# A change to a kernel

A Trainium2 kernel in Tile for eight cores. Each change is traced through the code before it is run; then its result is given, and at the end why.

## The inputs

From the reference program:

~~~python
kernel_name = 'mk_conv_preact_d1_conv_nchw512_483e7f'
_drawn_inputs = setup_float32
def setup_float32(seed: int = 0):
    np.random.seed(seed)
    _w = jnp.asarray
    def _rec_inputs():
        import jax
        import jax.numpy as jnp
        _gk = jax.random.key(0)
        x = -0.0006322 + 1.001 * jax.random.normal(jax.random.fold_in(_gk, 1), (2, 512, 53, 53), jnp.float32)
        return x
    x = _rec_inputs()
    def _L0_conv_setup():
        import jax, jax.numpy as jnp
        import numpy as np
        B, C, H, W = (2, 512, 53, 53)
        N_HEADS = 8
        D_HEAD = C // N_HEADS
        key = jax.random.key(0)
        k1, k2, k3, k4 = jax.random.split(key, 4)
        scale = D_HEAD ** (-0.5)
        return {'x': jax.random.normal(k1, (B, C, H, W), dtype=jnp.float32), 'w_in': jax.random.normal(k2, (3 * C, C), dtype=jnp.float32) * 0.02, 'pos_h': jax.random.normal(k3, (H, D_HEAD), dtype=jnp.float32) * scale, 'pos_w': jax.random.normal(k4, (W, D_HEAD), dtype=jnp.float32) * scale}
    _L0_conv_all = _L0_conv_setup()
    _L0_conv_in = {k: v for k, v in _L0_conv_all.items() if k in ('w_in', 'pos_h', 'pos_w', )}
    del _L0_conv_all
    return {
        "x": x,
        "L0_conv_w_in": _L0_conv_in["w_in"],
        "L0_conv_pos_h": _L0_conv_in["pos_h"],
        "L0_conv_pos_w": _L0_conv_in["pos_w"],
    }
def setup_float32(seed=0):
    import zlib
    import numpy as np
    out = dict(_drawn_inputs(seed))
    spreads = {}
    factors = {'L0_conv_pos_h': 8.0, 'L0_conv_pos_w': 8.0}
    for name, (base, spread) in spreads.items():
        noise = np.random.default_rng([zlib.crc32(name.encode()), seed]).standard_normal(out[name].shape)
        drawn = base * np.exp(spread * noise) if base else spread * noise
        out[name] = jnp.asarray(drawn.astype(out[name].dtype))
    for name, factor in factors.items():
        out[name] = (out[name] * factor).astype(out[name].dtype)
    return out
def setup_inputs():
    return {k: jnp.asarray(v).astype(jnp.bfloat16) for k, v in setup_float32(0).items()}
~~~

## The kernel

This version passes the check below.

~~~python
import concourse.bass as bass
from concourse import mybir
FP32 = mybir.dt.float32
BF16 = mybir.dt.bfloat16
ALU = mybir.AluOpType
ACTF = mybir.ActivationFunctionType
ET = mybir.EngineType
HW = 2809
HWP = 2816
NJ = 22
IB = [(0, 512), (512, 512), (1024, 512), (1536, 512), (2048, 505), (2553, 256)]
CH = [(0, 512), (512, 512), (1024, 512), (1536, 512), (2048, 512), (2560, 256)]
SHIFT = 44.0
DV = 1864
WARM = 6
def input_shard_spec():
    return {"x": ("core_a", None, None, None)}
def kernel(tc, ins, outs):
    nc = tc.nc
    x, w_in, pos_h, pos_w = ins["x"], ins["L0_conv_w_in"], ins["L0_conv_pos_h"], ins["L0_conv_pos_w"]
    out = outs[0]
    pid = nc.partition_id()
    xv = x[:, :, :, :].rearrange("b (t p) h w -> p (b t) (h w)", p=128)
    outv = out[:, :, :, :].rearrange("b (t p) h w -> p (b t) (h w)", p=128)
    hp = pid % 4
    with (
        tc.tile_pool(name="const", bufs=1) as cp,
        tc.tile_pool(name="big", bufs=1) as big,
        tc.tile_pool(name="ptile", bufs=28) as pp,
        tc.tile_pool(name="psum_s", bufs=12) as sp,
        tc.tile_pool(name="fin", bufs=1) as fin,
        tc.tile_pool(name="pss", bufs=2, space=bass.MemoryType.PSUM) as pss,
        tc.tile_pool(name="psb", bufs=1, space=bass.MemoryType.PSUM) as psb,
    ):
        evs = [big.tile([128, 8, n], BF16, name=f"ev{k}") for k, (_, n) in enumerate(IB)]
        r2 = cp.tile([128, 8, 2], FP32, name="r2")
        xt = big.tile([128, 4, HWP], BF16, name="xt")
        xo = big.tile([128, HW], BF16, name="xo")
        wr = big.tile([128, 3, 512], BF16, name="wr")
        ph = cp.tile([53, 2, 64], BF16, name="ph")
        pw = cp.tile([53, 2, 64], BF16, name="pw")
        ident = cp.tile([128, 128], BF16, name="ident")
        gB = cp.tile([128, 128], FP32, name="gB")
        epst = cp.tile([128, 1], FP32, name="epst")
        vaug = big.tile([128, NJ, 2, 64], BF16, name="vaug")
        ones = cp.tile([128, 2, 64], BF16, name="ones")
        wT = big.tile([128, 4, 384], BF16, name="wT")
        wS = big.tile([128, 4, 384], BF16, name="wS")
        embT = big.tile([128, HWP], FP32, name="embT")
        phT = cp.tile([128, 53], FP32, name="phT")
        pwT = cp.tile([128, 53], FP32, name="pwT")
        qT = big.tile([128, HWP], BF16, name="qT")
        kT = big.tile([128, HWP], BF16, name="kT")
        bqv = cp.tile([128, 2], FP32, name="bqv")
        scr = big.tile([128, 1152], BF16, name="scr")
        def B(i, shape, dt, name):
            return psb.tile(shape, dt, name=name, tag=f"b{i}")
        with tc.collective(replica_groups=[list(range(8))], shared_outs=[e[:] for e in evs] + [r2[:]], sems=7) as cc, \
                tc.manual_schedule(engines={ET.PE, ET.DVE, ET.Activation, ET.Pool}):
            nc.scalar.preload_act_table_set("natural_log_exp_and_others")
            nc.scalar.dma_start(out=ph[:], in_=pos_h[:, :].unsqueeze(1).broadcast_to([53, 2, 64]))
            nc.scalar.dma_start(out=pw[:], in_=pos_w[:, :].unsqueeze(1).broadcast_to([53, 2, 64]))
            nc.sync.dma_start(out=xo[:, 0:DV], in_=xv[:, bass.ds(hp, 1), 0:DV])
            nc.sync.dma_start(out=xo[:, DV:HW], in_=xv[:, bass.ds(hp, 1), DV:HW])
            for g in (1, 0, 2):
                nc.sync.dma_start(out=wr[:, g, :], in_=w_in[bass.ds(hp * 128 + g * 512, 128), :])
            nc.sync.dma_start(out=xt[:, :, 0:512], in_=xv[:, :, 0:512])
            nc.vector.memset(ident[:], 1.0)
            nc.vector.memset(gB[:], DV / (16.0 * HW))
            nc.vector.memset(epst[:], 1e-5)
            nc.vector.memset(ones[:], 1.0)
            nc.vector.memset(embT[:, HW:HWP], 0.0)
            nc.gpsimd.affine_select(out=ident[:], in_=ident[:], compare_op=ALU.is_equal, fill=0.0, base=0,
                                    pattern=[[-1, 128]], channel_multiplier=1)
            gBv = gB[:].rearrange("p (a b) -> p a b", b=16)
            nc.gpsimd.affine_select(out=gBv, in_=gBv, compare_op=ALU.is_ge, fill=0.0, base=0,
                                    pattern=[[-16, 8], [0, 16]], channel_multiplier=1)
            nc.gpsimd.affine_select(out=gBv, in_=gBv, compare_op=ALU.is_ge, fill=0.0, base=15,
                                    pattern=[[16, 8], [0, 16]], channel_multiplier=-1)
            nc.gpsimd.affine_select(out=ones[:, 1, :], in_=ones[:, 1, :], compare_op=ALU.is_ge, fill=0.0,
                                    base=HW - 128 * (NJ - 1) - 1, pattern=[[0, 64]], channel_multiplier=-1)
            for i, (src, dst) in enumerate(((ph, phT), (pw, pwT))):
                pt2 = B(i, [128, 1024], BF16, "ptp")
                nc.tensor.transpose(pt2[:, 0:53], src[:].rearrange("p a b -> p (a b)"), ident[0:53, 0:53])
                nc.scalar.activation(dst[:], pt2[:, 0:53], ACTF.Copy, scale=0.125)
            def emb_rows(r0, rn):
                nc.gpsimd.tensor_tensor(
                    out=embT[:, r0 * 53:(r0 + rn) * 53].rearrange("p (a b) -> p a b", b=53),
                    in0=phT[:, r0:r0 + rn].unsqueeze(2).broadcast_to([128, rn, 53]),
                    in1=pwT[:].unsqueeze(1).broadcast_to([128, rn, 53]), op=ALU.add)
            emb_rows(0, 10)
            emb_rows(10, 22)
            bst = cp.tile([128, 4, 6], FP32, name="bst")
            mv = cp.tile([128, 2], FP32, name="mv")
            asum = cp.tile([128, 2], FP32, name="asum")
            gst = cp.tile([128, 2], FP32, name="gst")
            mr = cp.tile([128, 2], FP32, name="mr")
            nv = cp.tile([128, 1], FP32, name="nv")
            rm = cp.tile([128, 4, 2], FP32, name="rm")
            mb = cp.tile([128, 4], BF16, name="mb")
            q4 = DV // 4
            for ci in range(4):
                nc.vector.bn_stats(bst[:, ci, :], xo[:, ci * q4:(ci + 1) * q4])
            nc.scalar.activation(scr[:, 0:HW - DV], xo[:, DV:HW], ACTF.Identity, scale=1.0 / DV, accum_out=asum[:, 0:1])
            nc.scalar.activation(scr[:, 0:HW - DV], xo[:, DV:HW], ACTF.Square, scale=DV ** -0.5, accum_out=asum[:, 1:2])
            nc.vector.bn_aggr(mv[:], bst[:].rearrange("p a b -> p (a b)"))
            nc.vector.scalar_tensor_tensor(out=mv[:, 1:2], in0=mv[:, 0:1], scalar=mv[:, 0:1], in1=mv[:, 1:2],
                                           op0=ALU.mult, op1=ALU.add)
            for c0, cn in ((512, 1024), (1536, HW - 1536)):
                nc.scalar.dma_start(out=xt[:, :, c0:c0 + cn], in_=xv[:, :, c0:c0 + cn])
            wtp = []
            for g in (1, 0, 2):
                pt = B(g, [128, 2, 4, 128], BF16, "wtp")
                for t in range(4):
                    nc.tensor.transpose(pt[:, 0, t, :], wr[:, g, t * 128:(t + 1) * 128], ident[:])
                wtp.append((g, pt))
            gp = B(3, [128, 512], FP32, "gp")
            nc.tensor.matmul(gp[:, 0:2], lhsT=gB[:], rhs=mv[:], start=True, stop=False)
            nc.tensor.matmul(gp[:, 0:2], lhsT=gB[:], rhs=asum[:], start=False, stop=True)
            nc.vector.tensor_copy(gst[:], gp[:, 0:2])
            nc.vector.scalar_tensor_tensor(out=nv[:], in0=gst[:, 0:1], scalar=gst[:, 0:1], in1=gst[:, 1:2],
                                           op0=ALU.mult, op1=ALU.subtract)
            nc.scalar.activation(nv[:], nv[:], ACTF.Ln, scale=-1.0, bias=epst[:])
            nc.scalar.activation(mr[:, 1:2], nv[:], ACTF.Exp, scale=-0.5)
            nc.vector.tensor_copy(mr[:, 0:1], gst[:, 0:1])
            inc = cc.remote_dma_broadcast_einops(r2[:], mr[:], remote_sem=cc.sems[6], repeat="R p f -> S p R f")
            cc.wait_inc(cc.sems[6], inc, acquire=[r2[:]])
            for g, pt in wtp:
                nc.vector.tensor_copy(wT[:, :, g * 128:(g + 1) * 128], pt[:, 0, :, :])
            wu = pss.tile([128, 2, 512], FP32, name="S")
            for _ in range(WARM):
                nc.tensor.matmul(wu[:, 0, :], lhsT=ident[:], rhs=xt[:, 0, 0:512], start=True, stop=True)
            nc.gpsimd.tensor_copy(rm[:], r2[:, bass.ds((pid // 4) * 4, 4), :])
            emb_rows(32, 21)
            nc.gpsimd.memset(xt[:, :, HW:HWP], 0.0)
            for t in range(4):
                if t == 3:
                    nc.scalar.activation(wS[:, t, 0:256], wT[:, t, 0:256], ACTF.Copy, scale=rm[:, t, 1:2])
                else:
                    nc.vector.tensor_scalar(wS[:, t, 0:256], wT[:, t, 0:256], rm[:, t, 1:2], None, op0=ALU.mult)
            nc.vector.tensor_scalar(mb[:], rm[:, :, 0], -1.0, None, op0=ALU.mult)
            nc.scalar.activation(wS[:, 3, 256:384], wT[:, 3, 256:384], ACTF.Copy, scale=rm[:, 3, 1:2])
            def mm_q(qp, c0, cn):
                for t in range(4):
                    nc.tensor.matmul(qp, lhsT=wS[:, t, 0:128], rhs=xt[:, t, c0:c0 + cn], start=(t == 0), stop=(t == 3))
            def mm_k(kp, c0, cn):
                for t in range(4):
                    nc.tensor.matmul(kp, lhsT=wS[:, t, 128:256], rhs=xt[:, t, c0:c0 + cn], start=(t == 0), stop=(t == 3))
            def ev_k(kp, c0, cn):
                nc.vector.scalar_tensor_tensor(out=kT[:, c0:c0 + cn], in0=kp, scalar=8.0, in1=embT[:, c0:c0 + cn],
                                               op0=ALU.mult, op1=ALU.add)
            def bias(bp, col, w0):
                for t in range(4):
                    nc.tensor.matmul(bp[:, 0:1], lhsT=wS[:, t, w0:w0 + 128], rhs=mb[:, t:t + 1], start=(t == 0), stop=(t == 3))
                nc.vector.tensor_copy(bqv[:, col:col + 1], bp[:, 0:1])
            def proj_q(c, b):
                c0, cn = CH[c]
                qp = B(b, [128, 512], FP32, "qp")
                mm_q(qp[:, 0:cn], c0, cn)
                nc.vector.tensor_scalar(qT[:, c0:c0 + cn], qp[:, 0:cn], bqv[:, 0:1], None, op0=ALU.add)
            def proj_k(c, b):
                c0, cn = CH[c]
                kp = B(b, [128, 512], FP32, "kp")
                mm_k(kp[:, 0:cn], c0, cn)
                ev_k(kp[:, 0:cn], c0, cn)
            def proj_v(c, b):
                vp = B(b, [128, 4, 128], FP32, "vp")
                n = min(4, NJ - 4 * c)
                for jj in range(n):
                    j = 4 * c + jj
                    for t in range(4):
                        nc.tensor.matmul(vp[:, jj, :], lhsT=xt[:, t, j * 128:(j + 1) * 128], rhs=wS[:, t, 256:384],
                                         start=(t == 0), stop=(t == 3))
                nc.vector.tensor_copy(vaug[:, c * 4:c * 4 + n, :, :],
                                      vp[:, 0:n, :].rearrange("p a (h d) -> p a h d", h=2))
            steps = []
            for k, (i0, n) in enumerate(IB):
                per = 2 if n == 256 else 1
                for j0 in range(0, NJ, per):
                    steps.append((k, j0, per))
            nst = len(steps)
            def paired(s):
                k, j0, per = steps[s]
                return (j0 // per) % 2 == 1 and j0 < NJ - 2
            Pt, St, acc, lac = {}, {}, {}, {}
            def emit_S(s):
                k, j0, per = steps[s]
                i0, n = IB[k]
                S = pss.tile([128, 2, 512], FP32, name="S")
                for jj in range(per):
                    j = j0 + jj
                    for c in range(2):
                        for h in range(2):
                            o = slice(64 * h, 64 * h + 64)
                            nc.tensor.matmul(S[64 * c:64 * c + 64, h, jj * n:jj * n + n],
                                             lhsT=kT[o, j * 128 + 64 * c:j * 128 + 64 * c + 64],
                                             rhs=qT[o, i0:i0 + n], start=True, stop=True)
                P = pp.tile([128, 2, 512], BF16, name="P")
                nc.scalar.activation(P[:, :, 0:per * n], S[:, :, 0:per * n], ACTF.Exp, bias=-SHIFT)
                Pt[s] = P
            def emit_sum(s):
                k, j0, per = steps[s]
                m = IB[k][1] * per
                t = sp.tile([128, 2, 512], BF16, name="ps")
                nc.vector.tensor_tensor(out=t[:, :, 0:m], in0=Pt[s - 1][:, :, 0:m], in1=Pt[s][:, :, 0:m], op=ALU.add)
                St[s] = t
            def emit_av(s):
                k, j0, per = steps[s]
                n = IB[k][1]
                if j0 == 0:
                    acc[k] = B(2 * (k % 2), [128, 512], FP32, "acc")
                for jj in range(per):
                    j = j0 + jj
                    for h in range(2):
                        nc.tensor.matmul(acc[k][64 * h:64 * h + 64, 0:n], lhsT=vaug[:, j, h, :],
                                         rhs=Pt[s][:, h, jj * n:jj * n + n], start=(j == 0), stop=(j == NJ - 1))
            def emit_l(s):
                k, j0, per = steps[s]
                n = IB[k][1]
                single = not paired(s)
                src = Pt[s] if single else St[s]
                if k not in lac:
                    lac[k] = B(2 * (k % 2) + 1, [128, 512], FP32, "lac")
                    first = True
                else:
                    first = False
                for u in range(per):
                    end = single and j0 + u == NJ - 1
                    for h in range(2):
                        nc.tensor.matmul(lac[k][64 * h:64 * h + 64, 0:n], lhsT=ones[:, 1 if end else 0, :],
                                         rhs=src[:, h, u * n:u * n + n], start=(first and u == 0), stop=end)
            def fin_tasks(k):
                i0, n = IB[k]
                lastb = k == len(IB) - 1
                o = fin.tile([128, 512], FP32, name="o")
                rc = fin.tile([128, 512], FP32, name="rc")
                res = fin.tile([128, 512], BF16, name="res")
                def rec(a, b):
                    nc.vector.reciprocal(rc[:, a:b], lac[k][:, a:b])
                def mul():
                    nc.vector.tensor_tensor(out=o[:, 0:n], in0=acc[k][:, 0:n], in1=rc[:, 0:n], op=ALU.mult)
                def send():
                    eng = nc.vector
                    eng.scalar_tensor_tensor(out=res[:, 0:n], in0=o[:, 0:n], scalar=bqv[:, 1:2], in1=xo[:, i0:i0 + n],
                                             op0=ALU.add, op1=ALU.add)
                    ev = evs[k]
                    inc = cc.remote_dma_broadcast_einops(ev[:], res[:, 0:n], remote_sem=cc.sems[k], repeat="R p f -> S p R f")
                    cc.wait_inc(cc.sems[k], inc, acquire=[ev[:]])
                    nc.sync.dma_start(out=outv[:, :, i0:i0 + n], in_=ev[:])
                if lastb:
                    h = n // 2
                    def rec_last():
                        nc.scalar.activation(rc[:, h:n], lac[k][:, h:n], ACTF.Ln)
                        nc.scalar.activation(rc[:, h:n], rc[:, h:n], ACTF.Exp, scale=-1.0)
                        rec(0, h)
                    return [(0.85, rec_last), (0.35, mul), (0.35, send)]
                t = [(0.45, lambda a=a: rec(a, min(a + 64, n))) for a in range(0, n, 64)]
                return t + [(0.6, mul), (0.6, send)]
            kp = B(0, [128, 512], FP32, "kp")
            mm_k(kp[:, 0:256], 0, 256)
            ev_k(kp[:, 0:256], 0, 256)
            bias(B(3, [128, 512], FP32, "bp"), 0, 0)
            qp = B(1, [128, 512], FP32, "qp")
            mm_q(qp[:, 0:512], 0, 512)
            nc.scalar.activation(qT[:, 256:512], qp[:, 256:512], ACTF.Identity, bias=bqv[:, 0:1])
            nc.vector.tensor_scalar(qT[:, 0:256], qp[:, 0:256], bqv[:, 0:1], None, op0=ALU.add)
            kp = B(2, [128, 512], FP32, "kp")
            mm_k(kp[:, 0:256], 256, 256)
            emit_S(0)
            ev_k(kp[:, 0:256], 256, 256)
            emit_S(1)
            for t in range(3):
                nc.vector.tensor_scalar(wS[:, t, 256:384], wT[:, t, 256:384], rm[:, t, 1:2], None, op0=ALU.mult)
            SC, EX = 0.265, 0.904
            tm = {"pe": 0.0, "dve": 0.0}
            te = {0: EX, 1: 2 * EX}
            vready = {}
            bq = [3, 0, 1, 2]
            cnt = [0]
            cur = [-1]
            def free_bank():
                cnt[0] += 1
                if cur[0] < 0:
                    return bq[(cnt[0] - 1) % 4]
                return 2 * ((cur[0] + 1) % 2) + cnt[0] % 2
            def did(cost):
                tm["pe"] += cost
            def dve(cost, after):
                tm["dve"] = max(tm["dve"], after + 0.15) + cost
                return tm["dve"] + 0.15
            def t_k(c):
                proj_k(c, free_bank())
                did(1.06 * CH[c][1] / 512)
                dve(0.62, tm["pe"])
            def t_q(c):
                proj_q(c, free_bank())
                did(1.06 * CH[c][1] / 512)
                dve(0.66, tm["pe"])
            def t_v(c):
                proj_v(c, free_bank())
                did(1.1)
                vready[c] = dve(0.6, tm["pe"])
            def t_b():
                bias(B(free_bank(), [128, 512], FP32, "bp"), 1, 256)
                did(0.12)
            proj = [(4 * c - 2, 1.06, lambda c=c: t_k(c)) for c in range(1, 6)]
            proj += [(4 * c + 3.5, 1.1, lambda c=c: t_v(c)) for c in range(6)]
            proj += [(22 * c - 3, 1.06, lambda c=c: t_q(c)) for c in range(1, 6)]
            proj += [(27, 0.12, t_b)]
            proj.sort(key=lambda t: t[0])
            avq, lq, finq = [], [], []
            lready = {}
            left = {}
            for s2, (k, j0, per) in enumerate(steps):
                avq.append(s2)
                left[k] = left.get(k, 0) + 1
                if paired(s2) or j0 >= NJ - 2:
                    lq.append(s2)
                    left[k] += 1
            avq.reverse()
            lq.reverse()
            def done(k):
                left[k] -= 1
                if left[k] == 0:
                    finq.extend(fin_tasks(k))
            def acost(s2):
                k, j0, per = steps[s2]
                return 0.265 * per * IB[k][1] / 512
            def try_av(force=False):
                if not avq:
                    return None
                s2 = avq[-1]
                k, j0, per = steps[s2]
                if s2 not in te:
                    return None
                if not force and te[s2] + 0.15 > tm["pe"]:
                    return None
                if any(j // 4 not in vready for j in range(j0, j0 + per)):
                    return None
                if not force and k == 0 and vready[j0 // 4] > tm["pe"]:
                    return None
                return s2
            def try_l(force=False):
                if not lq:
                    return None
                s2 = lq[-1]
                if s2 not in te:
                    return None
                r = lready.get(s2) if paired(s2) else te[s2] + 0.15
                if r is None or (not force and r > tm["pe"]):
                    return None
                return s2
            def run_av():
                s2 = avq.pop()
                cur[0] = max(cur[0], steps[s2][0])
                emit_av(s2)
                did(acost(s2))
                done(steps[s2][0])
            def run_l():
                s2 = lq.pop()
                cur[0] = max(cur[0], steps[s2][0])
                emit_l(s2)
                did(acost(s2))
                done(steps[s2][0])
            def sums(s):
                if s >= 0 and paired(s):
                    emit_sum(s)
                    lready[s] = dve(0.61, te[s])
            def fill(limit, s):
                while True:
                    a, l = try_av(), try_l()
                    if proj and (proj[0][0] <= s + 6 or (a is None and l is None)) and proj[0][0] <= s + 30:
                        if tm["pe"] + proj[0][1] > limit:
                            return
                        proj.pop(0)[2]()
                        continue
                    if a is None and l is None:
                        return
                    if l is not None and (a is None or l <= a):
                        if tm["pe"] + acost(l) > limit:
                            return
                        run_l()
                    else:
                        if tm["pe"] + acost(a) > limit:
                            return
                        run_av()
            for s in range(2, nst):
                sums(s - 2)
                npop = 0
                while finq and npop < 2 and tm["dve"] < te[s - 2] + 0.3:
                    c, fn = finq.pop(0)
                    fn()
                    tm["dve"] = max(tm["dve"], tm["pe"]) + c
                    npop += 1
                while proj and proj[0][0] <= s:
                    proj.pop(0)[2]()
                while avq and avq[-1] <= s - 26:
                    run_av()
                fill(te[s - 1] - SC - 0.2, s)
                emit_S(s)
                k, j0, per = steps[s]
                tm["pe"] = max(tm["pe"], te[s - 2] + 0.12) + SC
                te[s] = max(te[s - 1], tm["pe"] + 0.22) + 0.05 + 0.8333e-3 * 2 * per * IB[k][1]
            sums(nst - 2)
            sums(nst - 1)
            while avq or lq:
                a, l = try_av(True), try_l(True)
                if l is not None and (a is None or l <= a or l <= nst - 2):
                    run_l()
                else:
                    run_av()
            while finq:
                finq.pop(0)[1]()
~~~

## The check

Each version is built for the chip and then run in the instruction-level simulator with its race detector on. The run must end, and the outputs must be finite and agree with the reference within bounds. A version can fail by a data race, a semaphore race, a deadlock, NaN or inf, wrong values, a read of memory that it has not written, or a refusal by the build. The simulator fills memory that was never written with NaN and refuses most reads of bytes that still belong to an earlier tile. Tile gives a tile its slot at its first write; tiles of one tag take their slots in the order in which the code first writes them, while other ready work may be reordered; a deadlock over slots is found when the kernel is built.

## Change 1, to the kernel above

~~~diff
--- before.py
+++ after.py
@@ -12,7 +12,7 @@
 CH = [(0, 512), (512, 512), (1024, 512), (1536, 512), (2048, 512), (2560, 256)]
 SHIFT = 44.0
 DV = 1864
-WARM = 6
+WARM = 8
 def input_shard_spec():
     return {"x": ("core_a", None, None, None)}
 def kernel(tc, ins, outs):
@@ -106,8 +106,6 @@
             nc.vector.bn_aggr(mv[:], bst[:].rearrange("p a b -> p (a b)"))
             nc.vector.scalar_tensor_tensor(out=mv[:, 1:2], in0=mv[:, 0:1], scalar=mv[:, 0:1], in1=mv[:, 1:2],
                                            op0=ALU.mult, op1=ALU.add)
-            for c0, cn in ((512, 1024), (1536, HW - 1536)):
-                nc.scalar.dma_start(out=xt[:, :, c0:c0 + cn], in_=xv[:, :, c0:c0 + cn])
             wtp = []
             for g in (1, 0, 2):
                 pt = B(g, [128, 2, 4, 128], BF16, "wtp")
@@ -123,6 +121,9 @@
             nc.scalar.activation(nv[:], nv[:], ACTF.Ln, scale=-1.0, bias=epst[:])
             nc.scalar.activation(mr[:, 1:2], nv[:], ACTF.Exp, scale=-0.5)
             nc.vector.tensor_copy(mr[:, 0:1], gst[:, 0:1])
+            for c0, cn in ((512, 1024), (1536, HW - 1536)):
+                nc.vector.tensor_copy(xt[:, 0, c0:c0 + 1], gst[:, 0:1])
+                nc.sync.dma_start(out=xt[:, :, c0:c0 + cn], in_=xv[:, :, c0:c0 + cn])
             inc = cc.remote_dma_broadcast_einops(r2[:], mr[:], remote_sem=cc.sems[6], repeat="R p f -> S p R f")
             cc.wait_inc(cc.sems[6], inc, acquire=[r2[:]])
             for g, pt in wtp:
@@ -208,41 +209,54 @@
                 k, j0, per = steps[s]
                 n = IB[k][1]
                 if j0 == 0:
-                    acc[k] = B(2 * (k % 2), [128, 512], FP32, "acc")
+                    acc[k] = [B(r, [128, 512], FP32, "acc") for r in range(2)]
                 for jj in range(per):
                     j = j0 + jj
-                    for h in range(2):
-                        nc.tensor.matmul(acc[k][64 * h:64 * h + 64, 0:n], lhsT=vaug[:, j, h, :],
-                                         rhs=Pt[s][:, h, jj * n:jj * n + n], start=(j == 0), stop=(j == NJ - 1))
+                    for r in range(2):
+                        rr = slice(64 * r, 64 * r + 64)
+                        for h in range(2):
+                            nc.tensor.matmul(acc[k][r][64 * h:64 * h + 64, 0:n], lhsT=vaug[rr, j, h, :],
+                                             rhs=Pt[s][rr, h, jj * n:jj * n + n], start=(j == 0), stop=(j == NJ - 1))
             def emit_l(s):
                 k, j0, per = steps[s]
                 n = IB[k][1]
                 single = not paired(s)
                 src = Pt[s] if single else St[s]
                 if k not in lac:
-                    lac[k] = B(2 * (k % 2) + 1, [128, 512], FP32, "lac")
+                    lac[k] = [B(2 + r, [128, 512], FP32, "lac") for r in range(2)]
                     first = True
                 else:
                     first = False
                 for u in range(per):
                     end = single and j0 + u == NJ - 1
-                    for h in range(2):
-                        nc.tensor.matmul(lac[k][64 * h:64 * h + 64, 0:n], lhsT=ones[:, 1 if end else 0, :],
-                                         rhs=src[:, h, u * n:u * n + n], start=(first and u == 0), stop=end)
+                    for r in range(2):
+                        rr = slice(64 * r, 64 * r + 64)
+                        for h in range(2):
+                            nc.tensor.matmul(lac[k][r][64 * h:64 * h + 64, 0:n], lhsT=ones[rr, 1 if end else 0, :],
+                                             rhs=src[rr, h, u * n:u * n + n], start=(first and u == 0), stop=end)
+            fo, fl = {}, {}
+            def join(dst, two, k, eng):
+                n = IB[k][1]
+                t = fin.tile([128, 512], FP32, name=dst, bufs=2)
+                if eng is nc.scalar:
+                    yield 0.0, lambda: nc.scalar.copy(t[:, 0:n], two[0][:, 0:n])
+                else:
+                    yield 0.6, lambda: nc.vector.tensor_copy(t[:, 0:n], two[0][:, 0:n])
+                yield 0.6, lambda: nc.vector.tensor_tensor(out=t[:, 0:n], in0=two[1][:, 0:n], in1=t[:, 0:n], op=ALU.add)
+                (fo if dst == "o" else fl)[k] = t
             def fin_tasks(k):
                 i0, n = IB[k]
                 lastb = k == len(IB) - 1
-                o = fin.tile([128, 512], FP32, name="o")
+                o, ls = fo[k], fl[k]
                 rc = fin.tile([128, 512], FP32, name="rc")
-                res = fin.tile([128, 512], BF16, name="res")
+                res = fin.tile([128, 512], BF16, name="res", bufs=2)
                 def rec(a, b):
-                    nc.vector.reciprocal(rc[:, a:b], lac[k][:, a:b])
+                    nc.vector.reciprocal(rc[:, a:b], ls[:, a:b])
                 def mul():
-                    nc.vector.tensor_tensor(out=o[:, 0:n], in0=acc[k][:, 0:n], in1=rc[:, 0:n], op=ALU.mult)
+                    nc.vector.tensor_tensor(out=o[:, 0:n], in0=o[:, 0:n], in1=rc[:, 0:n], op=ALU.mult)
                 def send():
-                    eng = nc.vector
-                    eng.scalar_tensor_tensor(out=res[:, 0:n], in0=o[:, 0:n], scalar=bqv[:, 1:2], in1=xo[:, i0:i0 + n],
-                                             op0=ALU.add, op1=ALU.add)
+                    nc.vector.scalar_tensor_tensor(out=res[:, 0:n], in0=o[:, 0:n], scalar=bqv[:, 1:2], in1=xo[:, i0:i0 + n],
+                                                   op0=ALU.add, op1=ALU.add)
                     ev = evs[k]
                     inc = cc.remote_dma_broadcast_einops(ev[:], res[:, 0:n], remote_sem=cc.sems[k], repeat="R p f -> S p R f")
                     cc.wait_inc(cc.sems[k], inc, acquire=[ev[:]])
@@ -250,7 +264,7 @@
                 if lastb:
                     h = n // 2
                     def rec_last():
-                        nc.scalar.activation(rc[:, h:n], lac[k][:, h:n], ACTF.Ln)
+                        nc.scalar.activation(rc[:, h:n], ls[:, h:n], ACTF.Ln)
                         nc.scalar.activation(rc[:, h:n], rc[:, h:n], ACTF.Exp, scale=-1.0)
                         rec(0, h)
                     return [(0.85, rec_last), (0.35, mul), (0.35, send)]
@@ -277,12 +291,9 @@
             vready = {}
             bq = [3, 0, 1, 2]
             cnt = [0]
-            cur = [-1]
             def free_bank():
                 cnt[0] += 1
-                if cur[0] < 0:
-                    return bq[(cnt[0] - 1) % 4]
-                return 2 * ((cur[0] + 1) % 2) + cnt[0] % 2
+                return bq[(cnt[0] - 1) % 4]
             def did(cost):
                 tm["pe"] += cost
             def dve(cost, after):
@@ -305,24 +316,34 @@
                 did(0.12)
             proj = [(4 * c - 2, 1.06, lambda c=c: t_k(c)) for c in range(1, 6)]
             proj += [(4 * c + 3.5, 1.1, lambda c=c: t_v(c)) for c in range(6)]
-            proj += [(22 * c - 3, 1.06, lambda c=c: t_q(c)) for c in range(1, 6)]
-            proj += [(27, 0.12, t_b)]
+            proj += [(19, 1.06, lambda: t_q(1)), (20, 0.12, t_b)]
             proj.sort(key=lambda t: t[0])
             avq, lq, finq = [], [], []
             lready = {}
-            left = {}
+            nav, nl = {}, {}
             for s2, (k, j0, per) in enumerate(steps):
                 avq.append(s2)
-                left[k] = left.get(k, 0) + 1
+                nav[k] = nav.get(k, 0) + 1
                 if paired(s2) or j0 >= NJ - 2:
                     lq.append(s2)
-                    left[k] += 1
+                    nl[k] = nl.get(k, 0) + 1
             avq.reverse()
             lq.reverse()
-            def done(k):
-                left[k] -= 1
-                if left[k] == 0:
+            afree = [0.0]
+            lfree = [0.0]
+            def done(k, cntr, free, dst, two):
+                cntr[k] -= 1
+                if cntr[k]:
+                    return
+                lastb = k == len(IB) - 1
+                for c, fn in list(join(dst, two, k, nc.scalar if lastb else nc.vector)):
+                    fn()
+                    free[0] = dve(c, tm["pe"])
+                if nav[k] == 0 and nl[k] == 0:
                     finq.extend(fin_tasks(k))
+                    if k + 2 < len(IB):
+                        t_q(k + 2)
+                        afree[0] = lfree[0] = tm["dve"] + 0.15
             def acost(s2):
                 k, j0, per = steps[s2]
                 return 0.265 * per * IB[k][1] / 512
@@ -337,7 +358,9 @@
                     return None
                 if any(j // 4 not in vready for j in range(j0, j0 + per)):
                     return None
-                if not force and k == 0 and vready[j0 // 4] > tm["pe"]:
+                if not force and ((k == 0 and vready[j0 // 4] > tm["pe"]) or (j0 == 0 and afree[0] > tm["pe"])):
+                    return None
+                if j0 == 0 and (proj or (k > 0 and nl[k - 1])):
                     return None
                 return s2
             def try_l(force=False):
@@ -346,22 +369,25 @@
                 s2 = lq[-1]
                 if s2 not in te:
                     return None
+                k = steps[s2][0]
+                if k not in lac and (proj or (k > 0 and nav[k - 1]) or (not force and lfree[0] > tm["pe"])):
+                    return None
                 r = lready.get(s2) if paired(s2) else te[s2] + 0.15
                 if r is None or (not force and r > tm["pe"]):
                     return None
                 return s2
             def run_av():
                 s2 = avq.pop()
-                cur[0] = max(cur[0], steps[s2][0])
                 emit_av(s2)
                 did(acost(s2))
-                done(steps[s2][0])
+                k = steps[s2][0]
+                done(k, nav, afree, "o", acc[k])
             def run_l():
                 s2 = lq.pop()
-                cur[0] = max(cur[0], steps[s2][0])
                 emit_l(s2)
                 did(acost(s2))
-                done(steps[s2][0])
+                k = steps[s2][0]
+                done(k, nl, lfree, "ls", lac[k])
             def sums(s):
                 if s >= 0 and paired(s):
                     emit_sum(s)
@@ -369,7 +395,7 @@
             def fill(limit, s):
                 while True:
                     a, l = try_av(), try_l()
-                    if proj and (proj[0][0] <= s + 6 or (a is None and l is None)) and proj[0][0] <= s + 30:
+                    if proj and True:
                         if tm["pe"] + proj[0][1] > limit:
                             return
                         proj.pop(0)[2]()
@@ -395,7 +421,10 @@
                 while proj and proj[0][0] <= s:
                     proj.pop(0)[2]()
                 while avq and avq[-1] <= s - 26:
-                    run_av()
+                    if try_av(True) is None:
+                        run_l()
+                    else:
+                        run_av()
                 fill(te[s - 1] - SC - 0.2, s)
                 emit_S(s)
                 k, j0, per = steps[s]
~~~

### Trace

1. Hunks in order.
 - `WARM` 6→8: two more matmuls into `wu` (tag S).
 - The two `xt` loads leave the scalar queue. They now follow the `mr` copy on sync, each after a one-column vector write into `xt`.
 - `acc[k]` becomes two tiles (b0, b1) and `lac[k]` two (b2, b3). Their matmuls contract 64 partitions each.
 - `join` adds the halves into tiles "o" and "ls" (bufs=2). `res` also gets bufs=2, and `fin_tasks` reads `fo`/`fl`.
 - `free_bank` loses `cur`; only q1 and the bias stay in `proj`.
 - `left` becomes `nav`/`nl`, and `done` joins and calls `t_q(k + 2)`.
 - `try_av`/`try_l` gain gates; `fill` pops `proj` freely; the forced loop may call `run_l`.

2. Warm-up. All eight matmuls read `ident` and `xt[:, 0, 0:512]` with start and stop set. The first sync load of `xt` covers those columns, and the new writes start at column 512. Nothing reads `wu`, so its slot frees after the last matmul.

3. Moved loads. `nc.vector.tensor_copy(xt[:, 0, c0:c0 + 1], gst[:, 0:1])` touches columns 512 and 1536 of t=0 and casts fp32 to bf16 in SBUF. Does the junk survive? Each DMA covers `c0:c0+cn` for all four t, so it overwrites that column, and the overlap makes Tile order the DMA after the copy. The first reader past column 511 is `proj_k(1)`, written later. Pool's memset covers 2809..2815, next to the DMA's end at 2808. All columns have a writer.

4. Row halves. `vaug[rr, j, h, :]` and `Pt[s][rr, ...]` share start partition 0 or 64, and the output starts at 64h, so tile positions are (64r, 64h). Can two row tiles write one bank, which the Trainium skill's PSUM page says software must prevent? r picks a tile of its own, b0 against b1 or b2 against b3, each 2 KiB and one bank. In `emit_S` row half h writes bank h of S. No pair meets.

5. Flags. start at j==0 occurs once per (r, h); the h halves lie in different quadrants, so neither `first_mm` clears the other. For `lac`, `first` is computed once before the r loop, so both halves get start at u=0. The last entry has `end` true at j=21. `ones[rr, 1, :]` keeps partitions below 121, so r=1 keeps 64..120. The half sums add up to the former total.

6. `join`. `list(join(...))` exhausts the generator, so `fo`/`fl` are set, and then the lambdas run. The copy reads one PSUM tile; the add takes `two[1]` from PSUM and t from SBUF, so there is one PSUM tensor input. Columns 0:n are written before `rec`, `mul` and `send` read them. `fin_tasks` runs only when `nav[k]` and `nl[k]` are both zero, hence after both joins. Block 5 copies on ACT, legal from PSUM.

7. Space. PSUM: S takes 2×2 banks, b0..b3 four, eight in all. SBUF per partition: big 112770 (evs 44944, xt 22528, xo 5618, wr 3072, vaug 5632, wT and wS 6144, embT 11264, qT and kT 11264, scr 2304); P 28·2048=57344; ps 24576; fin 4096+4096+2048+2048=12288; const about 2432 with padding. The total is 209410, and about 209440 with big's padding. About 208 KiB is usable, leaving about 3.4 KB.

8. Projections. The `fill` limit is `te[s-1]-0.465`; in steady state pe is about te[s-3]+0.385 and the limit te[s-3]+1.343, so a 1.06 task does not fit and most go by threshold. k1 goes at s=2 (needed at step 4), k5 at s=18 (needed at 20), q1 at s=19 (needed at 22), the bias at about 20, v5 at s=22. At the latest `proj` is empty from s=24.

9. Does gating AV until then exhaust the 28 P slots? At s=23 room is about 0.8, enough for AV(0). In the same `fill` two more operations go: l(1), AV(1). P(28) waits for AV(0) and sum(1), both written earlier. Forcing at `s - 26` keeps AV lag below 28, and at s=26 `try_av(True)` finds `proj` empty.

10. The 12 sum slots. The sums of block 0 are steps 1..19 (ten), then 23 and 25; sum(27), written at s=29, needs l(1), written at s=23. With `l <= a`, l keeps pace with AV, and the singles l(20), l(21) go beside AV(20), AV(21). The vector queue is not parked behind a later matmul.

11. Is q written before use, now that `t_q(2)` hangs on block 0 finishing? S(44) is the first reader. Block 0 needs 22 AV + 12 l = 34 operations, about 9.0 µs; from s=23 the budget is about 0.64 per step, ending near s=36. Block 1 then starts near 41 and ends about 55, before step 66; block 2 ends near 72, before 88; block 3 near 90, before 110. `IB[5]` needs columns 2553..2808, and `t_q(4)` and `t_q(5)` cover them.

12. Bank order. `t_q(k+2)` is written inside the `done` that empties block k. acc[k+1] cannot start while `nl[k]` is nonzero, nor lac[k+1] while `nav[k]` is. So after block 0, tag b0 runs acc[0][0], join, qp (cnt 14 gives `bq[1]`=0), evacuation, acc[1][0]; no first write waits for a release written later.

13. Forced `run_l`. It runs only if AV is held, which with `proj` empty means j0==0 and `nl[k-1]` nonzero. The popped l belongs to that earlier block, whose sums are long written. In the tail either l or AV is always admissible, since block 5's l waits only for `nav[4]`.

14. Could "o" or "ls" deadlock on two slots? o(k+2) needs `send(k)` earlier on the vector queue. Block 0's ten tasks are queued near s=36 and block 2 joins near 72; vector load per block is about 14 µs of 20. Block 3's tasks have about twenty steps before block 5's join. `rc` has one slot, and `finq` is first-in first-out.

15. Leftovers. `cur` and `left` have no remaining reader. `res` with two slots only loosens the wait on sends; semaphores and `wait_inc` calls are unchanged. How the collective issues its sends is not printed.

16. Weighing. No step found a fault. The riskiest new access is `emit_S(44)` reading `qT`, which `t_q(k + 2)` in `done` writes near s=36. Next come the row-half writes, closed by `[B(r, [128, 512], FP32, "acc") for r in range(2)]`. The remaining doubt is the modelled timing and about 3.4 KB of SBUF margin. The forecast is a pass.

Verdict before the run: it passes the check (chance of passing: 82 in 100).

### Result

The version passed the check.

## Why change 1 passed

A near version deadlocked:

~~~text
concourse.bass_interp.DeadlockException: Deadlock detected!
Tile ls_2367 (needed by I-2368, InstTensorCopy from kernel.py::242) is waiting for a slot of tag 'ls' (without tag= or offset=, a tile's tag is its name) of pool 'fin' (bufs=1); all of that tag's slots are held by ls_2111.
If the tiles on a line above must be live at the same time, raise bufs= for their tag or give some of them another tag.
Core 0, ins I-2369, InstTensorTensor from kernel.py::245 deadlocked waiting for instruction I-2368, InstTensorCopy from kernel.py::242 to complete in instruction I-2369
[cut]
~~~

From that version to this one:

~~~diff
--- before.py
+++ after.py
@@ -238,5 +238,5 @@
             def join(dst, two, k, eng):
                 n = IB[k][1]
-                t = fin.tile([128, 512], FP32, name=dst)
+                t = fin.tile([128, 512], FP32, name=dst, bufs=2)
                 if eng is nc.scalar:
                     yield 0.0, lambda: nc.scalar.copy(t[:, 0:n], two[0][:, 0:n])
~~~

The likeliest break was the slots of "o" and "ls". `done` writes the joins as soon as a block's matmuls are out, while the readers `rec`, `mul` and `send` go to `finq` and are written later.

The near version shows this. Counting from its header, `kernel.py::242` is `nc.scalar.copy(t[:, 0:n], two[0][:, 0:n])`, the arm only block 5 takes. Its `ls_2367` needs the single slot, held by `ls_2111`, likely block 4's. The loop `while avq or lq:` writes block 5's joins before `while finq:` writes what remains of block 4. So the vector add I-2369 waits for I-2368, I-2368 waits for the slot, and likely block 4's `rec`, which frees it, is written behind I-2369 on the same engine.

With `bufs=2`, block 5's ls needs only block 3's slot, and the step loop has about thirty steps after block 3 ends to write block 3's tasks. The same line gives "o" its second slot. The deciding rule comes from the message: a tile waits while all slots of its tag are held, so on an engine whose order `manual_schedule` fixes the release that ends that wait must not be written behind an instruction that depends on it.

On a chip. No chip run of this version is shown, and a pass in the simulator leaves that open.

The trace in hindsight. The forecast was right. Step 14 decided it, by asking whether two slots of "o" and "ls" suffice and testing block k+2 against block k; it did not name the tail, where block 4's tasks are likely still unwritten when block 5 joins.

Step 1 is false: "only q1 and the bias stay in `proj`". The five k and six v tasks stay too, 13 in all, as steps 8 and 12 then use.

Step 14's "about twenty steps" is also false: block 5's join cannot precede step 120, the last of 121, so from step 90 it is about thirty.

The pass settles the doubts over SBUF margin and modelled timing for the checker. Steps 8 to 11 rest on that model. Step 15 leaves the sends as unprinted.

To carry over. When a tile's first write is emitted at once but its readers are queued for later emission, count how many such tiles can be live at the loop's tail, where the last block's write may be emitted before the previous block's readers, and compare that with the tag's bufs.
